# A change to a kernel

A Trainium2 kernel in Tile for eight cores. Each change is traced through the code before it is run; then its result is given, and at the end why.

## The inputs

From the reference program:

~~~python
kernel_name = 'mk_seq_preln_d1_jaxref_r8_647397'
~~~

The reference program's inputs, by name, type and shape, before any split over the cores:

~~~text
L0_attn_x: bfloat16 [1, 2048, 128]
L0_attn_W_in: bfloat16 [2564, 128]
L0_attn_dw_weight: bfloat16 [256, 4]
L0_attn_dw_bias: bfloat16 [256]
L0_attn_W_out: bfloat16 [128, 256]
L0_attn_skip: bfloat16 [256]
L0_attn_dt_bias: bfloat16 [4]
L0_attn_theta_raw: bfloat16 [4, 128]
L0_attn_k_raw: bfloat16 [4, 128]
L0_ffn_router_w: bfloat16 [128, 8]
L0_ffn_router_b: bfloat16 [8]
L0_ffn_sw1: bfloat16 [128, 256]
L0_ffn_sb1: bfloat16 [256]
L0_ffn_sw2: bfloat16 [256, 128]
L0_ffn_sb2: bfloat16 [128]
L0_ffn_rw1: bfloat16 [8, 128, 256]
L0_ffn_rb1: bfloat16 [8, 256]
L0_ffn_rw2: bfloat16 [8, 256, 128]
L0_ffn_rb2: bfloat16 [8, 128]
~~~

## The kernel

This version passes the check below. Parts that the changes do not touch are left out, as marked.

~~~python
import numpy as np
import ml_dtypes
import concourse.bass as bass
from concourse import mybir
BF = mybir.dt.bfloat16
H = mybir.dt.float16
F32 = mybir.dt.float32
AF = mybir.ActivationFunctionType
OP = mybir.AluOpType
HB = 0.2
DT_MIN, DT_MAX = 0.0001, 0.1
K_MAX = 0.5
LN_EPS = 1e-5
L2_EPS = 1e-8
NT = 16
NC = 32
NG = 4
def input_shard_spec():
    hd = ("core_a", "core_b")
    return {
        "L0_attn_dw_weight": (hd, None),
        "L0_attn_dw_bias": (hd,),
        "L0_attn_skip": (hd,),
        "L0_attn_dt_bias": (hd,),
        "L0_attn_theta_raw": (hd, "hbm"),
        "L0_attn_k_raw": (hd, "hbm"),
    }
def _consts():
    t = np.arange(128)
    c2, half, tau = t // 64, (t // 32) % 2, t % 32
# ... lines 31 to 47 left out
def kernel(tc, ins, outs):
    nc = tc.nc
    V, S, P, T = nc.vector, nc.scalar, nc.gpsimd, nc.tensor
# ... lines 51 to 57 left out
    with tc.sbuf_pool(name="sb", bufs=1) as sb, \
            tc.sbuf_pool(name="wk", bufs=2) as wk, \
            tc.tile_pool(name="pmm", bufs=3, space=bass.MemoryType.PSUM) as pmm, \
            tc.tile_pool(name="pe_", bufs=2, space=bass.MemoryType.PSUM) as pe_, \
            tc.tile_pool(name="pz", bufs=2, space=bass.MemoryType.PSUM) as pz, \
            tc.tile_pool(name="po", bufs=1, space=bass.MemoryType.PSUM) as po:
        def mm_tile(shape, dt=F32, nm="mm"):
            return pmm.tile(shape, dt, tag="mm", name=nm)
        def sc_tile(shape, dt=F32, nm="sc"):
            return pe_.tile(shape, dt, tag="e", name=nm)
        def z_tile(shape, dt=F32, nm="z"):
            return pz.tile(shape, dt, tag="z", name=nm)
        def o_tile(shape, dt=F32, nm="o"):
            return po.tile(shape, dt, tag="o", name=nm)
        def tsc(eng, o, a, s1, op0=OP.mult, s2=None, op1=None):
            if s2 is None:
                eng.tensor_scalar(out=o, in0=a, scalar1=s1, scalar2=None, op0=op0)
            else:
                eng.tensor_scalar(out=o, in0=a, scalar1=s1, scalar2=s2, op0=op0, op1=op1)
        def tt(eng, o, a, b, op=OP.mult):
            eng.tensor_tensor(out=o, in0=a, in1=b, op=op)
        def stt(eng, o, a, s, b, op0=OP.mult, op1=OP.add):
            eng.scalar_tensor_tensor(out=o, in0=a, scalar=s, in1=b, op0=op0, op1=op1)
        ms = tc.manual_schedule(engines={mybir.EngineType.PE, mybir.EngineType.Activation, mybir.EngineType.DVE, mybir.EngineType.Pool})
        ms.__enter__()
        W = g["W_in"]
        apid = nc.scalar.partition_id()
        ahead = apid // 2
        wdt = sb.tile([128, 1], BF, name="wdt")
        nc.scalar.dma_start(out=wdt[:], in_=W[bass.ds(512 + ahead, 1), :].rearrange("o d -> d o"))
        S.preload_act_table_set("natural_log_exp_and_others")
        cb = sb.tile([128, 128], BF, name="cb")
        nc.sync.dma_start(out=cb[:], in_=cb_d[:, :])
        idb = cb[:, :]
        xin = sb.tile([128, NT, 128], BF, name="xin")
# ... lines 93 to 95 left out
        tk = sb.tile([128, 2, 64], BF, name="tk")
        P.dma_start(out=tk[:, 0, :], in_=g["theta_raw"][0].partition_broadcast(128))
        P.dma_start(out=tk[:, 1, :], in_=g["k_raw"][0].partition_broadcast(128))
        cf = sb.tile([128, 256], F32, name="cf")
        nc.sync.dma_start(out=cf[:], in_=cf_d[:, :])
        dtb = sb.tile([128, 1], BF, name="dtb")
        nc.sync.dma_start(out=dtb[:], in_=g["dt_bias"][:].partition_broadcast(128))
        ch = sb.tile([128, 448], H, name="ch")
# ... lines 104 to 110 left out
        idh = ch[:, 0:128]
# ... lines 112 to 118 left out
        wxn = sb.tile([64, 128], BF, name="wxn")
        P.dma_start(out=wxn[:], in_=W[bass.ds(256 + head * 64, 64), :])
        wbc = sb.tile([128, 4, 128], BF, name="wbc")
        P.dma_start(out=wbc[:], in_=W[bass.ds(516 + head * 512, 512), :].rearrange("(g n) d -> n g d", n=128))
        dww = sb.tile([64, 4], BF, name="dww")
# ... lines 124 to 127 left out
        wn = sb.tile([64, 4, 128], BF, name="wn")
        for gi in range(4):
            nc.sync.dma_start(out=wn[:, gi, :], in_=W[bass.ds(516 + shead * 512 + snh * 64 + gi * 128, 64), :])
        dwb = sb.tile([1, 64], BF, name="dwb")
        nc.sync.dma_start(out=dwb[:], in_=g["dw_bias"][:].unsqueeze(0))
        skb = sb.tile([128, 64], BF, name="skb")
        nc.sync.dma_start(out=skb[:], in_=g["skip"][:].partition_broadcast(128))
        wzn = sb.tile([128, 2, 128], BF, name="wzn")
        nc.sync.dma_start(out=wzn[:], in_=W[0:256, :].rearrange("(k p) d -> p k d", p=128))
        won = sb.tile([128, 256], BF, name="won")
        nc.sync.dma_start(out=won[:], in_=g["W_out"][:, :])
        b1n = sb.tile([9, 256], BF, name="b1n")
        ones = sb.tile([128, 128], BF, name="ones")
        V.memset(ones[:], 1.0)
        ebase = sb.tile([128, 8], F32, name="ebase")
        V.memset(ebase[:], float(np.e))
        nhalf = sb.tile([128, 2], F32, name="nhalf")
        V.memset(nhalf[:], -0.5)
        XT = sb.tile([128, 4 + 2048], H, name="XT")
        V.memset(XT[:, 0:4], 0.0)
        U = sb.tile([128, NT, 2, 64], H, name="U")
        QTb = [sb.tile([128, 4, 3, 64], H, name=f"QTb{i}") for i in range(3)]
        E = sb.tile([64, 33, 33], F32, name="E")
        V.memset(E[:], 0.0)
        V.memset(E[:, :, 0:1], 1.0)
        FSf = [sb.tile([128, 8, 68], H, name=f"FSf{i}") for i in range(NG)]
        FSg = [sb.tile([128, 8, 68], H, name=f"FSg{i}") for i in range(NG)]
# ... lines 155 to 157 left out
        WT = sb.tile([128, 9, 128], H, name="WT")
        FG = sb.tile([128, 2, 33], F32, name="FG")
# ... lines 160 to 162 left out
        cc = sb.tile([128, 7], F32, name="cc")
        dt2 = sb.tile([128, 2, 4, NT], H, name="dt2")
        dsq = sb.tile([128, NT], F32, name="dsq")
        ek = sb.tile([128, 2, 64], F32, name="ek")
        akr = sb.tile([128, 64], F32, name="akr")
        akh = sb.tile([128, 64], H, name="akh")
        RR = sb.tile([128, NT, 64], H, name="RR")
        cps = z_tile([128, 8], F32, "cps")
        dps = z_tile([128, 16], F32, "dps")
        xr = sb.tile([128, 2048], BF, name="xr")
        def raw(q):
            tp = mm_tile([128, 4, 128], BF, "tr")
            for j in range(4):
                T.transpose(tp[:, j, :], xin[:, 4 * q + j, :], idb)
            S.copy(xr[:, 512 * q:512 * q + 512], tp[:].rearrange("p a b -> p (a b)"))
        def dtmm(q):
            for j in range(4):
                k = 4 * q + j
                T.matmul(dps[:, k:k + 1], xr[:, 128 * k:128 * k + 128], wdt[:], start=True, stop=True)
        st = sb.tile([128, NT, 6], F32, name="st")
        mean = sb.tile([128, NT], F32, name="mean")
        rstd = sb.tile([128, NT], F32, name="rstd")
        xn = sb.tile([128, NT, 128], H, name="xn")
        nsw = sb.tile([128, 2], F32, name="nsw")
        lna = sb.tile([128, NT], F32, name="lna")
        lnb = sb.tile([128, NT], F32, name="lnb")
        def lnstat(lo, hi):
            sl = slice(lo, hi)
            me, mo = st[:, sl, 1], st[:, sl, 4]
            ve, vo = st[:, sl, 2], st[:, sl, 5]
            tt(V, lna[:, sl], me, mo, OP.subtract)
            tt(V, lnb[:, sl], ve, vo, OP.add)
            stt(V, lna[:, sl], lna[:, sl], 0.25, lna[:, sl], OP.mult, OP.mult)
            tsc(V, lnb[:, sl], lnb[:, sl], 1.0 / 128, OP.mult, LN_EPS, OP.add)
            tt(V, mean[:, sl], me, mo, OP.add)
            tt(V, lnb[:, sl], lnb[:, sl], lna[:, sl], OP.add)
            tsc(V, mean[:, sl], mean[:, sl], 0.5)
            S.activation(lnb[:, sl], lnb[:, sl], AF.Ln)
            S.activation(rstd[:, sl], lnb[:, sl], AF.Exp, scale=-0.5)
        def xn_dve(k):
            tsc(V, xn[:, k, :], xin[:, k, :], mean[:, k:k + 1], OP.subtract, rstd[:, k:k + 1], OP.mult)
        def xt_T(q):
            tp = sc_tile([128, 4, 128], H, "tp")
            for j in range(4):
                T.transpose(tp[:, j, :], xn[:, 4 * q + j, :], idh)
            return tp
        def xt_copy(q, tp):
            S.copy(XT[:, 4 + 512 * q:516 + 512 * q], tp[:].rearrange("p a b -> p (a b)"))
        wnh = sb.tile([64, 4, 128], H, name="wnh")
        By, Bv, Cy, Cv = (wnh[:, i, :] for i in range(4))
        wxh = sb.tile([64, 128], H, name="wxh")
        dwf = sb.tile([64, 4], F32, name="dwf")
        DG = sb.tile([64, 10, 64], H, name="DG")
        dwbh = sb.tile([1, 64], BF, name="dwbh")
        skh = sb.tile([128, 64], F32, name="skh")
        P.memset(DG[:, 9, :], 0.0)
        P.tensor_copy(out=wxh[:], in_=wxn[:])
        P.tensor_copy(out=dwf[:], in_=dww[:])
        tt(P, DG[:, 5:9, :], id64.unsqueeze(1).to_broadcast([64, 4, 64]), dwf[:].unsqueeze(2).to_broadcast([64, 4, 64]))
        jk = o_tile([128, 512], F32, "jk")
        def keep_warm(n):
            for _ in range(n):
                T.matmul(jk[:, 0:256], idb, xr[:, 0:256], start=True, stop=True, skip_group_check=True)
        raw(0)
        T.matmul(cps[:, 6:7], ones[:], wdt[:], start=True, stop=True, skip_group_check=True)
        raw(1)
        S.activation(ek[:], tk[:], AF.Exp, scale=-1.0)
        S.activation(ek[:], ek[:], AF.Ln, bias=1.0)
        for k in range(8):
            V.bn_stats(out=st[:, k, :], in_=xin[:, k, :])
        raw(2)
        for k in range(8, 12):
            V.bn_stats(out=st[:, k, :], in_=xin[:, k, :])
        raw(3)
        for k in range(12, 16):
            V.bn_stats(out=st[:, k, :], in_=xin[:, k, :])
        S.copy(nsw[:, 1:2], dtb[:])
        S.activation(nsw[:, 0:1], cps[:, 6:7], AF.Copy, scale=-1.0)
        lnstat(0, 16)
# ... lines 242 to 244 left out
        nmr = sb.tile([128, 2], F32, name="nmr")
# ... lines 246 to 249 left out
        P.tensor_copy(out=wnh[:], in_=wn[:])
        P.tensor_copy(out=dwbh[:], in_=dwb[:])
        dt = sb.tile([128, NT], F32, name="dt")
        GR = sb.tile([128, 2, 128], H, name="GR")
        stt(V, dt[:], mean[:], nsw[:, 0:1], dps[:])
        xn_dve(0)
        tt(V, dt[:], dt[:], rstd[:])
        xn_dve(1)
        tsc(V, dt[:], dt[:], nsw[:, 1:2], OP.add, 20.0, OP.min)
        S.activation(dt[:], dt[:], AF.Exp)
        S.activation(dt[:], dt[:], AF.Ln, bias=1.0)
# ... lines 261 to 272 left out
        for o in (0, 64):
            S.activation(akr[o:o + 32, :], ek[o:o + 32, 1, :], AF.Copy, scale=K_MAX)
            S.activation(akr[o + 32:o + 64, :], ek[o + 32:o + 64, 0, :], AF.Square, scale=float(np.pi))
        S.copy(GR[:], gp[:])
        P.tensor_copy(out=akh[:], in_=akr[:])
        tt(P, akh[64:128, :], akr[64:128, :], akh[64:128, :], OP.subtract)
        tt(P, RR[:], akh[:].unsqueeze(1).to_broadcast([128, NT, 64]), mk16.unsqueeze(2).to_broadcast([128, NT, 64]))
        dl = sb.tile([128, 2, NT, 2], F32, name="dl")
        xn_dve(4)
        for hf in range(2):
            tt(V, dl[:, hf, :, :], dt[:].unsqueeze(2).to_broadcast([128, NT, 2]),
               selm[:, hf, :].unsqueeze(1).to_broadcast([128, NT, 2]))
        dcp = z_tile([64, 32], F32, "dcp")
        T.matmul(dcp[:], dl[:].rearrange("p a b c -> p (a b c)"), selr, start=True, stop=True)
        for i in range(2):
            T.matmul(cps[64 * i:64 * i + 64, 0:6], akr[0:64, :], selc[0:64, 6 * i:6 * i + 6], start=True, stop=True, skip_group_check=True)
        keep_warm(2)
        xt_copy(0, tp0)
        S.copy(cc[:, 0:6], cps[:, 0:6])
        cA, ck, cnA, cnk, ccd, cco = (cc[:, i:i + 1] for i in range(6))
        tsc(P, cc[64:128, 5:6], cc[64:128, 5:6], 0.0, OP.mult, -1.0, OP.add)
        rho = sb.tile([64, 32], F32, name="rho")
        pf = sb.tile([64, 32], F32, name="pf")
        om = sb.tile([64, 32], F32, name="om")
        dth = sb.tile([128, NT], H, name="dth")
        V.tensor_copy(out=dth[:], in_=dt[:])
        tt(V, dsq[:], dt[:], dt[:])
        V.tensor_copy(out=dt2[:, 0, 0, :], in_=dt[:])
        xn_dve(5)
        V.tensor_copy(out=dt2[:, 0, 2, :], in_=dsq[:])
        tsc(V, om[:], dcp[:], -1.0 / HB, OP.mult, 1.0, OP.add)
        xn_dve(6)
        V.reciprocal(out=rho[:], in_=om[:])
        V.tensor_tensor_scan(out=pf[:], data0=om[:], data1=om[:], initial=1.0, op0=OP.mult, op1=OP.bypass)
        tsc(V, rho[:], rho[:], -1.0, OP.add)
        tS = sb.tile([128, 2, 2], F32, name="tS")
        tP = sb.tile([128, 2, 2, 16], F32, name="tP")
        def tables(eng):
            m = 1
            while m <= 16:
                eng.tensor_copy(out=tS[:, :, 0], in_=FG[:, :, m])
                tsc(eng, tS[:, 0, 1:2], FG[:, 1, m:m + 1], cnA)
                tsc(eng, tS[:, 1, 1:2], FG[:, 1, m:m + 1], cnk, OP.mult, FG[:, 0, m:m + 1], OP.add)
                tt(eng, tP[:, :, :, 0:m], FG[:, :, 1:m + 1].unsqueeze(1).to_broadcast([128, 2, 2, m]),
                   tS[:].unsqueeze(3).to_broadcast([128, 2, 2, m]))
                tt(eng, FG[:, :, m + 1:2 * m + 1], tP[:, :, 0, 0:m], tP[:, :, 1, 0:m], OP.add)
                m *= 2
        dA, dnA, dnk, dnkA, dn1 = (DG[:, i, :] for i in range(5))
# ... lines 321 to 328 left out
            ([(By, dz)], [(By, dA)]),
            ([(By, dA)], [(By, dnkA)]),
            ([(By, dnA)], [(By, dz)]),
        ]
        WXT = sb.tile([128, 4, 64], H, name="WXT")
        XDT = sb.tile([128, 2048], H, name="XDT")
        u = sb.tile([128, NT, 64], H, name="u")
        nrm = sb.tile([128, 2, NT], F32, name="nrm")
        scu = sb.tile([128, NT], F32, name="scu")
        sku = sb.tile([128, NT, 64], F32, name="sku")
        LD2 = sb.tile([128, NT, 64], H, name="LD2")
        IVs = [sb.tile([128, 8, 2, 32], H, name=f"IV{i}") for i in range(NG)]
        WZT = sb.tile([128, 256], BF, name="WZT")
        WOT = sb.tile([128, 2, 128], BF, name="WOT")
        XTo = sb.tile([128, 256], H, name="XTo")
        sz = sb.tile([128, 2, 256], H, name="sz")
        b1T = sb.tile([128, 2, 9], F32, name="b1T")
        PP = sb.tile([64, 33, 33], H, name="PP")
        PTs = sb.tile([33, NC, 2, 32], H, name="PTs")
        TTT = sb.tile([33, 2, 128], H, name="TTT")
        dtT = sb.tile([128, 128], H, name="dtT")
        nps = o_tile([128, 2, NT], F32, "nps")
        POOL_EN = (1, 3)
        ens, yps = {}, {}
        pairs = [(q, i) for q in range(4) for i in range(2)]
        def yp_mm(x):
            q, i = pairs[x]
            yp = (z_tile if x in (2, 7) else mm_tile)([128, 512], F32, "yp")
            T.matmul(yp[:], GR[:, i, :], XT[:, 4 + 512 * q:516 + 512 * q], start=True, stop=True)
            yps[x] = yp
            if x in POOL_EN:
                yc = wk.tile([128, 512], H, name="yc", bufs=3)
                S.copy(yc[:], yp[:])
                yps[x] = yc
        def en_mul(x, h=None):
            q, i = pairs[x]
            if not h:
                ens[x] = wk.tile([128, 512], H, name="en", bufs=8)
            en = ens[x]
            lo, hi = (0, 512) if h is None else (256 * h, 256 * h + 256)
            tt(P if x in POOL_EN else V, en[:, lo:hi], yps[x][:, lo:hi], XT[:, 4 + 512 * q + lo:4 + 512 * q + hi])
        def en_mm(x):
            q, i = pairs[x]
            for j in range(4):
                k = 4 * q + j
                T.matmul(nps[:, i, k:k + 1], ens[x][:, 128 * j:128 * j + 128], ones[:, 0:1], start=True, stop=True, skip_group_check=True)
        def ld(q):
            ldp = mm_tile([128, 4, 64], F32, "ldp")
            T.matmul(ldp[:], dtT[:], RR[:, 4 * q:4 * q + 4, :], start=True, stop=True)
            S.activation(LD2[:, 4 * q:4 * q + 4, :], ldp[:], AF.Ln, bias=1.0)
        def iv(gi):
            lp = sc_tile([128, 4, 128], F32, "lp")
            for j in range(4):
                k = 4 * gi + j
                for a in range(2):
                    T.matmul(lp[64 * a:64 * a + 64, j, :], LD2[:, k, :], trih, start=True, stop=True, skip_group_check=True)
            S.activation(IVs[gi][:].rearrange("p c a t -> p (c a t)"), lp[:].rearrange("p a b -> p (a b)"), AF.Exp, scale=-1.0)
        def weights(k0):
            ks = list(range(k0, min(k0 + 4, 9)))
            wp = sc_tile([128, 4, 128], F32, "wp")
            for k in ks:
                for h2 in range(2):
                    ts_ = terms[k][h2]
                    for n, (src, dg) in enumerate(ts_):
                        T.matmul(wp[:, k - k0, 64 * h2:64 * h2 + 64], src, dg, start=(n == 0), stop=(n == len(ts_) - 1), skip_group_check=True)
            S.copy(WT[:, k0:k0 + len(ks), :], wp[:, 0:len(ks), :])
        def xdt(q, eng):
            bc = (sc_tile if eng is P else mm_tile)([128, 4, 128], F32, "bc")
            for j in range(4):
                k = 4 * q + j
                T.matmul(bc[:, j, :], dth[:, k:k + 1].to_broadcast([128, 128]), idh, start=True, stop=True)
            src = bc
            if eng is P:
                src = wk.tile([128, 4, 128], H, name="bcs", bufs=3)
                S.copy(src[:], bc[:])
            def mul(lo=0, hi=512):
                tt(eng, XDT[:, 512 * q + lo:512 * q + hi], src[:].rearrange("p a b -> p (a b)")[:, lo:hi], XT[:, 4 + 512 * q + lo:4 + 512 * q + hi])
            return mul
        def conv(q, pieces=1):
            up = mm_tile([128, 8, 64], F32, "up")
            T.matmul(up[:], ones[0:1, 0:128], dwbh[:].unsqueeze(1).to_broadcast([1, 8, 64]), start=True, stop=False, skip_group_check=True)
            for k in range(8):
                tk0 = 4 + 128 * (8 * q + k)
                for j in range(4):
                    T.matmul(up[:, k, :], XT[:, tk0 - 3 + j:tk0 - 3 + j + 128], WXT[:, j, :], start=False, stop=(j == 3), skip_group_check=True)
                if k < 7 and (k + 1) % (8 // pieces) == 0:
                    yield
            S.activation(u[:, 8 * q:8 * q + 8, :], up[:], AF.Silu)
            yield
        def umul(eng, lo, hi):
            for c2 in range(2):
                ps = slice(64 * c2, 64 * c2 + 64)
                tt(eng, U[ps, lo:hi, c2, :], u[ps, lo:hi], scu[ps, lo:hi].unsqueeze(2).to_broadcast([64, hi - lo, 64]))
        def skmul(q):
            tt(P, sku[:, 8 * q:8 * q + 8], u[:, 8 * q:8 * q + 8], skh[:].unsqueeze(1).to_broadcast([128, 8, 64]))
        def inputs(gi):
            t0 = 512 * gi
            xs = XT[:, 4 + t0:516 + t0]
            xds = XDT[:, t0:t0 + 512]
            return xs, xds, *(v.rearrange("p (c a t) -> p c a t", c=8, a=2) for v in (xs, xds))
        def k_pa(gi):
            xs, xds, _, _ = inputs(gi)
            pa = mm_tile([128, 8, 2, 32], F32, "pa")
            paf = pa[:].rearrange("p c a t -> p (c a t)")
            T.matmul(paf, WT[:, 6, :], xds, start=True, stop=False)
            T.matmul(paf, WT[:, 0, :], xs, start=False, stop=True)
            return pa
        def k_pb(gi):
            _, _, xs4, xds4 = inputs(gi)
            pb = mm_tile([128, 8, 2, 32], F32, "pb")
            T.matmul(pb[:, :, 0, :], WT[:, 8, :], xds4[:, :, 0, :], start=True, stop=False, skip_group_check=True)
            T.matmul(pb[:, :, 1, :], WT[:, 7, :], xds4[:, :, 1, :], start=False, stop=False, skip_group_check=True)
            T.matmul(pb[:, :, 0, :], WT[:, 2, :], xs4[:, :, 0, :], start=False, stop=False, skip_group_check=True)
            T.matmul(pb[:, :, 1, :], WT[:, 1, :], xs4[:, :, 1, :], start=False, stop=True, skip_group_check=True)
            return pb
        def q_pa(gi):
            xs, _, _, _ = inputs(gi)
            pa = mm_tile([128, 8, 2, 32], F32, "pa")
            T.matmul(pa[:].rearrange("p c a t -> p (c a t)"), WT[:, 3, :], xs, start=True, stop=True)
            return pa
        def q_pb(gi):
            _, _, xs4, _ = inputs(gi)
            pb = mm_tile([128, 8, 2, 32], F32, "pb")
            T.matmul(pb[:, :, 0, :], WT[:, 4, :], xs4[:, :, 0, :], start=True, stop=False, skip_group_check=True)
            T.matmul(pb[:, :, 1, :], WT[:, 5, :], xs4[:, :, 1, :], start=False, stop=True, skip_group_check=True)
            return pb
        k0ab = []
        xown = sb.tile([128, 2, 128], BF, name="xown")
        w1 = sb.tile([128, 9, 256], BF, name="w1")
        w2 = sb.tile([128, 9, 2, 128], BF, name="w2")
        b2 = sb.tile([8, 128], BF, name="b2")
        b2s = sb.tile([1, 128], BF, name="b2s")
        rw = sb.tile([128, 8], BF, name="rw")
        rb = sb.tile([1, 8], BF, name="rb")
# ... lines 463 to 475 left out
        def fill():
# ... lines 477 to 498 left out
            dtp = z_tile([128, 128], H, "dtp")
            T.transpose(dtp[:], dt2[:].rearrange("p a b k -> p (a b k)"), idh)
            S.copy(dtT[:], dtp[:])
            yield
            en_mul(0, 0)
# ... lines 504 to 554 left out
            yield
            tsc(V, nrm[:], nps[:], 0.0, OP.max, L2_EPS, OP.add)
            S.activation(nrm[:], nrm[:], AF.Ln)
            S.activation(nrm[:], nrm[:], AF.Exp, scale=-0.5)
            iv(3)
            S.preload_act_table_set("silu_and_others")
# ... lines 561 to 564 left out
            yield
            tt(V, scu[:], dt[:], nrm[:, 0, :])
            k0ab.extend([k_pa(0), k_pb(0)])
            yield
            tsc(V, nrm[:, 1, :], nrm[:, 1, :], 16.0)
            yield
            yield
        tt(P, DG[:, 0:1, :], id64.unsqueeze(1), cc[0:64, 0:1].unsqueeze(2).to_broadcast([64, 1, 64]))
        tt(P, DG[:, 1:3, :], id64.unsqueeze(1).to_broadcast([64, 2, 64]), cc[0:64, 2:4].unsqueeze(2).to_broadcast([64, 2, 64]))
        tsc(P, cc[:, 6:7], cc[:, 0:1], cnk)
        tt(P, DG[:, 3:4, :], id64.unsqueeze(1), cc[0:64, 6:7].unsqueeze(2).to_broadcast([64, 1, 64]))
        tsc(P, DG[:, 4, :], id64, -1.0)
        xn_dve(7)
        tp1 = xt_T(1)
        xt_copy(1, tp1)
        xp = z_tile([128, 4, 64], F32, "xp")
        for j in range(4):
            T.matmul(xp[:, j, :], wxh[:], DG[:, 5 + j, :], start=True, stop=True)
        S.copy(WXT[:], xp[:])
        fl = fill()
        batches = {8: (1, 9), 16: (9, 17), 24: (17, 25), 28: (25, 29)}
        def scale(lo, hi):
            n = hi - lo
            tt(V, PP[:, lo:hi, :], E[:, lo:hi, :], pf[:, lo - 1:hi - 1].unsqueeze(2).to_broadcast([64, n, 33]))
        def emm(lo, hi):
            n = hi - lo
            ept = sc_tile([33, 8, 64], H, "ept")
            for i in range(lo, hi):
                T.transpose(ept[:, i - lo, :], PP[:, i, :], id64)
            S.copy(PTs[:, :, 1, lo - 1:hi - 1], ept[:, 0:n, 32:64].rearrange("p s c -> p c s"))
            S.copy(PTs[:, :, 0, 33 - hi:33 - lo].rearrange("p c s -> p s c")[:, ::-1, :], ept[:, 0:n, 0:32])
        for i in range(1, 33):
            stt(V, E[:, i, 1:i + 1], E[:, i - 1, 0:i], rho[:, i - 1:i], E[:, i - 1, 1:i + 1])
            next(fl, None)
            if i in batches:
                scale(*batches[i])
            if i in (10, 18, 25):
                emm(*{10: (1, 9), 18: (9, 17), 25: (17, 25)}[i])
            if i == 29:
                emm(25, 29)
        for _ in fl:
            pass
        scale(29, 33)
        ttp = sc_tile([33, 2, 128], F32, "ttp")
        for j in range(2):
            T.transpose(ttp[:, j, :], FG[:, j, :], idf)
        S.copy(TTT[:], ttp[:])
        EP = sb.tile([33, 64], H, name="EP")
        epl = z_tile([33, 64], H, "epl")
        T.transpose(epl[:], PP[:, 32, :], id64)
        V.tensor_copy(out=EP[:], in_=epl[:])
        emm(29, 33)
        ep = z_tile([128, 2, 2, 32], F32, "ep")
        for fi in range(2):
            T.matmul(ep[:, fi, :, :].rearrange("p a c -> p (a c)"), TTT[:, fi, :], EP[:], start=True, stop=True, skip_group_check=True)
        ef = sb.tile([128, 2, 2, 32], F32, name="ef")
        V.tensor_copy(out=ef[:], in_=ep[:])
        f1, g1 = ef[:, 0, 1, 0:31], ef[:, 1, 1, 0:31]
        f2, g2 = ef[:, 0, 0, 1:32], ef[:, 1, 0, 1:32]
        t_ = sb.tile([128, 10, 31], F32, name="t_")
        Fp, Gp, m1, m2, m3, m4, de, rd, ro, rr = (t_[:, i, :] for i in range(10))
        SC = sb.tile([128, 31, 2], F32, name="SC")
        PSI = [sb.tile([128, 8, 2, 64], H, name=f"PSI{i}") for i in range(4)]
        def mkpsi(i, lo, hi, eng):
            n = hi - lo
            tt(eng, PSI[i][:, lo:hi], eeh.unsqueeze(1).unsqueeze(1).to_broadcast([128, n, 2, 64]),
               SC[:, 8 * i + lo:8 * i + hi, :].unsqueeze(3).to_broadcast([128, n, 2, 64]))
        def trans():
            tt(V, m2, g1, g2)
            tt(V, m1, f1, f2)
            tt(V, m3, f1, g2)
            tt(V, m4, g1, f2)
            stt(V, Fp, m2, cnA, m1)
            tt(V, m3, m3, m4, OP.add)
            stt(V, Gp, m2, cnk, m3)
            tt(V, m4, Fp, Fp)
            tsc(V, m1, Gp, cA)
            tsc(V, ro, Gp, cco)
            stt(V, m1, Fp, cnk, m1)
            stt(V, rd, Gp, ccd, Fp)
            tt(V, m1, m1, Gp)
            yield
            tt(V, de, m1, m4, OP.add)
            V.reciprocal(out=rr, in_=de)
            for lo, a, b in ((0, rd, ro), (64, ro, rd)):
                sl = slice(lo, lo + 64)
                tt(V, SC[sl, :, 0], a[sl], rr[sl])
                tt(V, SC[sl, :, 1], b[sl], rr[sl])
# ... lines 653 to 655 left out
        O = sb.tile([128, NT, 64], H, name="O")
        KTs, QTs, KNs, STs = {}, {}, {}, {}
        def psi(c):
            return PSI[c // 8][:, c % 8, :, :].rearrange("p a b -> p (a b)")
        def field(gi, fi, tile_fn):
            fp = tile_fn([128, 8, 2, 32], F32, "fp")
            T.matmul(fp[:].rearrange("p c a t -> p (c a t)"), TTT[:, fi, :],
                     PTs[:, 8 * gi:8 * gi + 8, :, :].rearrange("p c a t -> p (c a t)"), start=True, stop=True)
            S.copy((FSf, FSg)[fi][gi][:].rearrange("p c (a t) -> p c a t", a=2)[:, :, :, 0:32], fp[:])
        def view(FS, off):
            return FS[:, :, 0:66].rearrange("p c (a t) -> p c a t", a=2)[:, :, :, off:off + 32]
        def prod1(gi, which, pa):
            p1 = wk.tile([128, 8, 2, 32], H, name="p1", bufs=3)
            tt(V, p1[:], pa[:], view(FSf[gi], which))
            return p1
        def prod2(gi, which, pb, p1, eng):
            if which == 0:
                KT = wk.tile([128, 8, 2, 32], H, name="KT", bufs=3)
                dst = KT[:].rearrange("p (j c) a t -> p j c (a t)", j=4)
                KTs[gi] = KT
            else:
                dst = QTb[gi % 3][:, :, 0:3:2, :]
                QTs[gi] = QTb[gi % 3]
            p2 = wk.tile([128, 8, 2, 32], H, name="p2", bufs=3)
            tt(V, p2[:], pb[:], view(FSg[gi], which))
            tt(eng, dst, p1[:].rearrange("p (j c) a t -> p j c (a t)", j=4), p2[:].rearrange("p (j c) a t -> p j c (a t)", j=4), OP.add)
        def ivmul(gi, which):
            iv_ = IVs[gi][:, :, which, :]
            if which == 0:
                dst = KTs[gi][:, :, 0, :]
            else:
                dst = QTs[gi][:, :, 0:3:2, 32:64]
                iv_ = iv_.rearrange("p (j c) t -> p j c t", j=4)
            tt(V, dst, dst, iv_)
        def kn(gi):
            KTf = KTs[gi][:].rearrange("p c a t -> p (c a t)")
            KN = wk.tile([128, 4, 128], H, name="KN")
            if gi == NG - 1:
                P.memset(KN[64:128, 3], 0.0)
            for lo, hi in ((0, 2), (2, 4)) if gi == 0 else ((0, 4),):
                kp = sc_tile([128, 4, 128], F32, "kp")
                for j in range(lo, hi):
                    for c2 in range(2):
                        c = 8 * gi + 2 * j + c2
                        if c < NC - 1:
                            T.matmul(kp[64 * c2:64 * c2 + 64, j, :], KTf[:, 128 * j + 64 * c2:128 * j + 64 * c2 + 64], psi(c), start=True, stop=True, skip_group_check=True)
                if hi < 4 or gi < NG - 1:
                    S.activation(KN[:, lo:hi], kp[:, lo:hi], AF.Copy, scale=1.0 / 16)
                else:
                    S.activation(KN[:, 0:3], kp[:, 0:3], AF.Copy, scale=1.0 / 16)
                    S.activation(KN[0:64, 3], kp[0:64, 3], AF.Copy, scale=1.0 / 16)
            KNs[gi] = KN
        def scores(gi):
            KTf = KTs[gi][:].rearrange("p c a t -> p (c a t)")
            sp = sc_tile([128, 4, 128], F32, "sp")
            for j in range(4):
                T.matmul(sp[:, j, :], KTf[:, 128 * j:128 * j + 128], QTs[gi][:, j, 0:3:2, :], start=True, stop=True)
            ST = wk.tile([128, 4, 128], H, name="ST")
            tt(V, ST[:], sp[:], cmask.unsqueeze(1).to_broadcast([128, 4, 128]))
            STs[gi] = ST
        zb = {}
        def zstep(c):
            if c == NC - 1:
                return
            gi, k, c2 = c // 8, c // 2, c % 2
            zt_ = z_tile([128, 512], F32, "zps")
            zp = zt_[:, 0:64]
            T.matmul(zp, KNs[gi][:, k % 4, :], U[:, k, c2, :], start=True, stop=(c == 0), skip_group_check=True)
            if c > 0:
                n = 256 if c < 12 else 128
                T.matmul(zt_[:, 256:256 + n], idh, XT[:, 0:n], start=False, stop=False, skip_group_check=True)
                T.matmul(zp, psi(c), zb[c][:], start=False, stop=True, skip_group_check=True)
            zn = wk.tile([128, 64], H, tag="zb", bufs=12, name="zb")
            S.copy(zn[:], zp)
            zb[c + 1] = zn
        def ostep(k):
            gi, j = k // 4, k % 4
            op_ = o_tile([128, 64], F32, "op_")
            for c2 in range(2):
                T.matmul(op_[:], STs[gi][:, j, :], U[:, k, c2, :], start=(c2 == 0), stop=False, skip_group_check=True)
            for c2 in range(2):
                if 2 * k + c2 > 0:
                    T.matmul(op_[:], QTs[gi][:, j, c2:c2 + 2, :].rearrange("p b t -> p (b t)"), zb[2 * k + c2][:], start=False, stop=(c2 == 1), skip_group_check=True)
            stt(V, O[:, k, :], op_[:], nrm[:, 1, k:k + 1], sku[:, k, :])
        for i in range(3):
            P.memset(QTb[i][:, :, 1, :], 0.0)
        P.memset(U[64:128, :, 0, :], 0.0)
        P.memset(U[0:64, :, 1, :], 0.0)
        field(0, 0, mm_tile)
        field(0, 1, sc_tile)
        xdt(1, P)()
        xdt(2, P)()
        next(conv(0))
        tr = trans()
        next(tr)
        p1 = prod1(0, 0, k0ab[0])
        next(tr)
        prod2(0, 0, k0ab[1], p1, V)
        ivmul(0, 0)
        umul(V, 0, 4)
        q0a = q_pa(0)
        q0b = q_pb(0)
        jk3 = o_tile([128, 512], F32, "jk3")
        for _ in range(2):
            T.matmul(jk3[:, 0:256], idh, XT[:, 0:256], start=True, stop=True, skip_group_check=True)
        kn(0)
        umul(P, 4, 8)
# ... lines 763 to 766 left out
        ivmul(0, 1)
        def gate_in():
            zt = mm_tile([128, 4, 128], BF, "zt")
            for i in range(2):
                T.transpose(zt[:, i, :], wzn[:, i, :], idb)
                T.transpose(zt[:, 2 + i, :], won[:, 128 * i:128 * i + 128], idb)
            S.copy(WZT[:], zt[:, 0:2, :].rearrange("p a b -> p (a b)"))
            S.copy(WOT[:], zt[:, 2:4, :])
        def gate():
            zgp = mm_tile([128, 2, 256], F32, "zgp")
            for i in range(2):
                T.matmul(zgp[:, i, :], WZT[:, 128 * i:128 * i + 128], XTo[:], start=True, stop=True)
            S.activation(sz[:], zgp[:], AF.Silu)
        def biases():
            bp = mm_tile([128, 2, 10], BF, "bp")
            for i in range(2):
                T.transpose(bp[:, i, 0:9], b1n[:, 128 * i:128 * i + 128], idb[0:9, 0:9])
            S.copy(b1T[:], bp[:, :, 0:9])
        def work():
            kab = {}
            def head(gi):
                field(gi, 0, mm_tile)
                mkpsi(gi, 0, 4, P)
                yield
                field(gi, 1, mm_tile)
                mkpsi(gi, 4, 8 if gi < NG - 1 else 7, P)
                yield
            def k1(gi):
                pa = k_pa(gi)
                yield
                pb = k_pb(gi)
                kab[gi] = pb, prod1(gi, 0, pa)
                yield
            extra = iter(())
            def more():
                next(extra, None)
            yield from head(1)
            scores(0)
            yield
            yield from k1(1)
            for gi in range(1, NG):
                if gi == 2:
                    extra = conv(1, 4)
                a = q_pa(gi)
                prod2(gi, 0, *kab[gi], V)
                ivmul(gi, 0)
                more()
                yield
                b = q_pb(gi)
                p1 = prod1(gi, 1, a)
                more()
                yield
                if gi + 1 < NG:
                    h_ = head(gi + 1)
                    next(h_)
                prod2(gi, 1, b, p1, V)
                ivmul(gi, 1)
                more()
                yield
                if gi + 1 < NG:
                    next(h_)
                more()
                if gi == 2:
                    umul(P, 8, 16)
                    skmul(1)
                yield
                kn(gi)
                yield
                if gi + 1 < NG:
                    kk = k1(gi + 1)
                    next(kk)
                else:
                    gate_in()
                yield
                scores(gi)
                yield
                if gi + 1 < NG:
                    next(kk)
                else:
                    gate()
                yield
            biases()
            yield
        wkr = work()
        for k in range(NT):
            for c in (2 * k, 2 * k + 1):
                while c // 8 not in KNs:
                    next(wkr)
                zstep(c)
                next(wkr, None)
            while k // 4 not in STs:
                next(wkr)
            ostep(k)
            if k < 4:
                next(wkr, None)
        S.preload_act_table_set("gelu_and_others")
        ms.__exit__(None, None, None)
        REC = sb.tile([128, 8, 2, 64], H, name="REC")
        with tc.collective(replica_groups=groups, shared_outs=[REC[:]], sems=1) as ccx:
            (recv,) = ccx.sems
            inc = ccx.remote_dma_broadcast_einops(
                REC[:].rearrange("p r k c -> p r (k c)"), O[:].rearrange("p k c -> p (k c)"), remote_sem=recv,
                rearrange="R p (S m) -> S p R m")
            ccx.wait_inc(recv, inc, acquire=[REC[:]])
        ms = tc.manual_schedule(engines={mybir.EngineType.PE, mybir.EngineType.Activation, mybir.EngineType.DVE, mybir.EngineType.Pool})
        ms.__enter__()
        jk2 = o_tile([128, 512], F32, "jk2")
        def keep_warm2(n):
            for _ in range(n):
                T.matmul(jk2[:], idh, XT[:, 0:512], start=True, stop=True, skip_group_check=True)
        keep_warm2(2)
        yT = sb.tile([128, 2, 256], H, name="yT")
        yps = []
        for i in range(2):
            yp = sc_tile([128, 2, 128], F32, "ytp")
            for k in range(2):
                for nh_ in range(2):
                    for hb in range(2):
                        T.matmul(yp[64 * hb:64 * hb + 64, k, :], REC[:, 4 * i + 2 * hb + nh_, k, :], idh, start=(nh_ == 0), stop=(nh_ == 1), skip_group_check=True)
            yps.append(yp)
        x1 = sb.tile([128, 2, 128], F32, name="x1")
        st2 = sb.tile([128, 2, 6], F32, name="st2")
        mv = sb.tile([128, 2, 2], F32, name="mv")
        rs2 = sb.tile([128, 2], F32, name="rs2")
        xn2 = sb.tile([128, 2, 128], H, name="xn2")
        x2T = sb.tile([128, 256], H, name="x2T")
# ... lines 893 to 897 left out
        for k in range(2):
            tt(V, x1[:, k, :], ap_[k][:], xown[:, k, :], OP.add)
        for k in range(2):
            V.bn_stats(out=st2[:, k, :], in_=x1[:, k, :])
        for k in range(2):
            V.bn_aggr(out=mv[:, k, :], in_=st2[:, k, :])
        tsc(V, rs2[:], mv[:, :, 1], LN_EPS, OP.add)
        tt(P, rs2[:], rs2[:], nhalf[:, 0:2], OP.pow)
        keep_warm2(7)
        x2p = sc_tile([128, 2, 128], H, "x2p")
        for k in range(2):
            tsc(V, xn2[:, k, :], x1[:, k, :], mv[:, k, 0:1], OP.subtract, rs2[:, k:k + 1], OP.mult)
            T.transpose(x2p[:, k, :], xn2[:, k, :], idh)
        V.tensor_copy(out=x2T[:], in_=x2p[:].rearrange("p a b -> p (a b)"))
        h1 = sb.tile([128, 9, 2, 256], H, name="h1")
        seq = [8, 0, 1, 2, 3, 4, 5, 6, 7]
        hps = {}
        def up_mm(e):
            hp = mm_tile([128, 2, 256], F32, "hp")
            for hh in range(2):
                T.matmul(hp[:, hh, :], w1[:, e, 128 * hh:128 * hh + 128], x2T[:], start=True, stop=True)
            hps[e] = hp
        def up_act(e):
            for hh in range(2):
                S.activation(h1[:, e, hh, :], hps[e][:, hh, :], AF.Gelu, bias=b1T[:, hh, e:e + 1])
        up_mm(8)
        rp = z_tile([128, 2, 8], F32, "rp")
        for k in range(2):
            T.matmul(rp[:, k, :], x2T[:, 128 * k:128 * k + 128], rw[:], start=True, stop=False)
            T.matmul(rp[:, k, :], ones[0:1, 0:128], rb[:], start=False, stop=True)
        lg = sb.tile([128, 2, 8], F32, name="lg")
        top = sb.tile([128, 2, 8], F32, name="top")
        nmx = sb.tile([128, 2], F32, name="nmx")
        th = sb.tile([128, 2, 8], F32, name="th")
        den = sb.tile([128, 2, 8], F32, name="den")
        ex = sb.tile([128, 2, 8], F32, name="ex")
        msk = sb.tile([128, 2, 8], F32, name="msk")
        sm = sb.tile([128, 2], F32, name="sm")
        wt = sb.tile([128, 2, 8], F32, name="wt")
        wtb = sb.tile([128, 2, 8], H, name="wtb")
        V.tensor_copy(out=lg[:], in_=rp[:])
# ... lines 939 to 946 left out
        up_act(0)
        tt(V, msk[:], lg[:], top[:, :, 1:2].to_broadcast([128, 2, 8]), OP.is_ge)
        tsc(V, den[:], th[:], -1.0, OP.mult, 1.0, OP.add)
        tsc(V, ex[:], th[:], 1.0, OP.add)
        V.reciprocal(out=den[:], in_=den[:])
        tt(V, ex[:], ex[:], den[:])
        V.reduce_sum(out=sm[:], in_=ex[:], axis=mybir.AxisListType.X)
        tt(V, ex[:], ex[:], msk[:])
        V.reciprocal(out=sm[:], in_=sm[:])
        tt(V, wt[:], ex[:], sm[:].unsqueeze(2).to_broadcast([128, 2, 8]))
        V.tensor_copy(out=wtb[:], in_=wt[:])
        fsh = z_tile([128, 2, 128], F32, "fsh")
        for k in range(2):
            ts = slice(128 * k, 128 * k + 128)
            T.matmul(fsh[:, k, :], ones[0:1, 0:128], b2s[:], start=(k == 0), stop=False, skip_group_check=True)
            for hh in range(2):
                T.matmul(fsh[:, k, :], h1[:, 8, hh, ts], w2[:, 8, hh, :], start=False, stop=False, skip_group_check=True)
        yo = sb.tile([128, 2, 128], BF, name="yo")
        wtT = sb.tile([8, 256], H, name="wtT")
        pes = {}
        def down(e):
            pe = sc_tile([128, 2, 128], F32, "pe")
            for hh in range(2):
                for k in range(2):
                    T.matmul(pe[:, k, :], h1[:, e, hh, 128 * k:128 * k + 128], w2[:, e, hh, :], start=(hh == 0 and k == 0), stop=(hh == 1), skip_group_check=True)
            for k in range(2):
                dst = yo[:, k, :] if e == 7 else x1[:, k, :]
                stt(V, dst, pe[:, k, :], wt[:, k, e:e + 1], x1[:, k, :])
# ... lines 975 to 989 left out
        EV = sb.tile([128, 8, 256], BF, name="EV")
# ... lines 991 to 999 left out
~~~

## The check

Each version is built for the chip and then run in the instruction-level simulator with its race detector on. The run must end, and the outputs must be finite and agree with the reference within bounds. A version can fail by a data race, a semaphore race, a deadlock, NaN or inf, wrong values, a read of memory that it has not written, or a refusal by the build. The simulator fills memory that was never written with NaN and refuses most reads of bytes that still belong to an earlier tile. Tile gives a tile its slot at its first write; tiles of one tag take their slots in the order in which the code first writes them, while other ready work may be reordered; a deadlock over slots is found when the kernel is built. The race detector takes semaphore waits and drains, with what follows from them, as order. Queue order serves between TensorE's matmuls and transposes, except in the row-tile case below; on another engine it does not order a compute instruction's write after an earlier compute instruction's read, whatever the distance. It also counts as data races, when nothing orders them, two engines on one PSUM bank and 32-partition quadrant, reads included; two matmuls from different row tiles of one tiling mode into one bank and quadrant; and two Pool instructions in which different Q7 cores both read or both write the same 16 partitions, the cores being counted from each operand's start partition. A wait on an engine's compute instruction covers its earlier compute instructions. Most reads of SBUF or PSUM bytes last written under another tensor's name are refused, padding included.

## Change 1, to the kernel above

~~~diff
--- before.py
+++ after.py
@@ -215,7 +215,11 @@
         DG = sb.tile([64, 10, 64], H, name="DG")
         dwbh = sb.tile([1, 64], BF, name="dwbh")
         skh = sb.tile([128, 64], F32, name="skh")
+        PTs = sb.tile([128, NC, 2, 32], H, name="PTs")
+        TTT = sb.tile([128, 2, 128], H, name="TTT")
         P.memset(DG[:, 9, :], 0.0)
+        P.memset(TTT[:], 0.0)
+        P.memset(PTs[:], 0.0)
         P.tensor_copy(out=wxh[:], in_=wxn[:])
         P.tensor_copy(out=dwf[:], in_=dww[:])
         tt(P, DG[:, 5:9, :], id64.unsqueeze(1).to_broadcast([64, 4, 64]), dwf[:].unsqueeze(2).to_broadcast([64, 4, 64]))
@@ -344,8 +348,6 @@
         sz = sb.tile([128, 2, 256], H, name="sz")
         b1T = sb.tile([128, 2, 9], F32, name="b1T")
         PP = sb.tile([64, 33, 33], H, name="PP")
-        PTs = sb.tile([33, NC, 2, 32], H, name="PTs")
-        TTT = sb.tile([33, 2, 128], H, name="TTT")
         dtT = sb.tile([128, 128], H, name="dtT")
         nps = o_tile([128, 2, NT], F32, "nps")
         POOL_EN = (1, 3)
@@ -591,8 +593,8 @@
             ept = sc_tile([33, 8, 64], H, "ept")
             for i in range(lo, hi):
                 T.transpose(ept[:, i - lo, :], PP[:, i, :], id64)
-            S.copy(PTs[:, :, 1, lo - 1:hi - 1], ept[:, 0:n, 32:64].rearrange("p s c -> p c s"))
-            S.copy(PTs[:, :, 0, 33 - hi:33 - lo].rearrange("p c s -> p s c")[:, ::-1, :], ept[:, 0:n, 0:32])
+            S.copy(PTs[0:33, :, 1, lo - 1:hi - 1], ept[:, 0:n, 32:64].rearrange("p s c -> p c s"))
+            S.copy(PTs[0:33, :, 0, 33 - hi:33 - lo].rearrange("p c s -> p s c")[:, ::-1, :], ept[:, 0:n, 0:32])
         for i in range(1, 33):
             stt(V, E[:, i, 1:i + 1], E[:, i - 1, 0:i], rho[:, i - 1:i], E[:, i - 1, 1:i + 1])
             next(fl, None)
@@ -608,7 +610,10 @@
         ttp = sc_tile([33, 2, 128], F32, "ttp")
         for j in range(2):
             T.transpose(ttp[:, j, :], FG[:, j, :], idf)
-        S.copy(TTT[:], ttp[:])
+        S.copy(TTT[0:33], ttp[:])
+        jk4 = o_tile([128, 512], F32, "jk4")
+        for _ in range(3):
+            T.matmul(jk4[:, 0:256], idh, XT[:, 0:256], start=True, stop=True, skip_group_check=True)
         EP = sb.tile([33, 64], H, name="EP")
         epl = z_tile([33, 64], H, "epl")
         T.transpose(epl[:], PP[:, 32, :], id64)
@@ -616,7 +621,7 @@
         emm(29, 33)
         ep = z_tile([128, 2, 2, 32], F32, "ep")
         for fi in range(2):
-            T.matmul(ep[:, fi, :, :].rearrange("p a c -> p (a c)"), TTT[:, fi, :], EP[:], start=True, stop=True, skip_group_check=True)
+            T.matmul(ep[:, fi, :, :].rearrange("p a c -> p (a c)"), TTT[0:33, fi, :], EP[:], start=True, stop=True, skip_group_check=True)
         ef = sb.tile([128, 2, 2, 32], F32, name="ef")
         V.tensor_copy(out=ef[:], in_=ep[:])
         f1, g1 = ef[:, 0, 1, 0:31], ef[:, 1, 1, 0:31]
@@ -722,25 +727,28 @@
             zp = zt_[:, 0:64]
             T.matmul(zp, KNs[gi][:, k % 4, :], U[:, k, c2, :], start=True, stop=(c == 0), skip_group_check=True)
             if c > 0:
-                n = 256 if c < 12 else 128
+                n = 256 if c < 8 else 128
                 T.matmul(zt_[:, 256:256 + n], idh, XT[:, 0:n], start=False, stop=False, skip_group_check=True)
                 T.matmul(zp, psi(c), zb[c][:], start=False, stop=True, skip_group_check=True)
             zn = wk.tile([128, 64], H, tag="zb", bufs=12, name="zb")
             S.copy(zn[:], zp)
             zb[c + 1] = zn
+        ops = {}
         def ostep(k):
             gi, j = k // 4, k % 4
-            op_ = o_tile([128, 64], F32, "op_")
+            if gi not in ops:
+                ops[gi] = o_tile([128, 4, 64], F32, "op_")
+            op_ = ops[gi][:, j, :]
             for c2 in range(2):
-                T.matmul(op_[:], STs[gi][:, j, :], U[:, k, c2, :], start=(c2 == 0), stop=False, skip_group_check=True)
+                T.matmul(op_, STs[gi][:, j, :], U[:, k, c2, :], start=(c2 == 0), stop=False, skip_group_check=True)
             for c2 in range(2):
                 if 2 * k + c2 > 0:
-                    T.matmul(op_[:], QTs[gi][:, j, c2:c2 + 2, :].rearrange("p b t -> p (b t)"), zb[2 * k + c2][:], start=False, stop=(c2 == 1), skip_group_check=True)
-            stt(V, O[:, k, :], op_[:], nrm[:, 1, k:k + 1], sku[:, k, :])
-        for i in range(3):
-            P.memset(QTb[i][:, :, 1, :], 0.0)
-        P.memset(U[64:128, :, 0, :], 0.0)
-        P.memset(U[0:64, :, 1, :], 0.0)
+                    T.matmul(op_, QTs[gi][:, j, c2:c2 + 2, :].rearrange("p b t -> p (b t)"), zb[2 * k + c2][:], start=False, stop=(c2 == 1), skip_group_check=True)
+        def oscale(gi, lo=0, hi=4):
+            ks = slice(4 * gi + lo, 4 * gi + hi)
+            tmp = wk.tile([128, 4, 64], F32, name="otmp")
+            tt(V, tmp[:, lo:hi], ops[gi][:, lo:hi], nrm[:, 1, ks].unsqueeze(2).to_broadcast([128, hi - lo, 64]))
+            tt(V, O[:, ks, :], tmp[:, lo:hi], sku[:, ks, :], OP.add)
         field(0, 0, mm_tile)
         field(0, 1, sc_tile)
         xdt(1, P)()
@@ -848,17 +856,28 @@
             biases()
             yield
         wkr = work()
+        LAG = 2
+        done = 0
+        def outs_to(n):
+            nonlocal done
+            while done < n:
+                while done // 4 not in STs:
+                    next(wkr)
+                ostep(done)
+                done += 1
+                if done % 4 == 0:
+                    oscale(done // 4 - 1)
         for k in range(NT):
             for c in (2 * k, 2 * k + 1):
                 while c // 8 not in KNs:
                     next(wkr)
                 zstep(c)
                 next(wkr, None)
-            while k // 4 not in STs:
-                next(wkr)
-            ostep(k)
+            outs_to(k + 1 - (LAG if k < 13 else NT - 1 - k))
             if k < 4:
                 next(wkr, None)
+        for _ in wkr:
+            pass
         S.preload_act_table_set("gelu_and_others")
         ms.__exit__(None, None, None)
         REC = sb.tile([128, 8, 2, 64], H, name="REC")
~~~

### Trace

1. Hunks in order.
 - Hunk 1: `PTs` and `TTT` become 128-partition tiles in `sb`, declared earlier. Two Pool memsets zero them whole.
 - Hunk 2: the old 33-partition declarations go.
 - Hunk 3: the two `S.copy` calls in `emm` write `PTs[0:33, ...]`.
 - Hunk 4: the copy writes `TTT[0:33]`. Three filler matmuls go into a new `jk4`, tag "o", pool `po` (bufs=1).
 - Hunk 5: the `ep` matmul reads `TTT[0:33, fi, :]`.
 - Hunk 6: the filler width in `zstep` switches at c=8. `op_` becomes one [128,4,64] PSUM tile per group. The scaling moves to `oscale` with a new `wk` tile `otmp`. Five Pool memsets are removed, over the middle block of each `QTb[i]` and the two off halves of `U`.
 - Hunk 7: `ostep` lags by up to two and `wkr` is drained after the loop.

2. `PTs` and `TTT`: does widening cost space or expose unwritten rows? Bytes per partition are unchanged: 32*2*32*2 = 4096 for `PTs` and 2*128*2 = 512 for `TTT`. A 33-partition tile already reserved those bytes on all 128 partitions. `field` now contracts over 128 partitions of both. Rows 33 to 127 hold the memset zeros, and rows 0 to 32 are overwritten by `emm` and the `TTT` copy. The memset precedes the copies in program order under the same tile names, so Tile adds the Pool-to-ACT wait. 0*0 adds nothing to the sums. The `ep` matmul pairs 33 rows of `TTT` with the 33-row `EP`, so its contraction sizes match. Sound.

3. `jk4`: can the "o" slot deadlock? The order of first writes in that tag is `jk`, `nps`, `jk4`, `jk3`, `op_` of group 0. The printed reader of `nps` is `tsc(V, nrm[:], nps[:], ...)` inside `fill`, and `for _ in fl: pass` exhausts `fill` before `jk4`. The width is 256 fp32, within a bank. The operands `idh` and `XT[:, 0:256]` were written long before. No cycle here.

4. `zstep` filler: c=8 to 11 now write columns 256 to 383 instead of 256 to 511. Those columns are never read; `S.copy(zn[:], zp)` reads 0 to 63. The filler has `start=False`, so it leaves the written-bits of `zp` set by the preceding `start=True` matmul. Harmless.

5. `op_` per group: [128,4,64] fp32 is 1024 bytes, one bank. The first matmul for each j has `start=True`, which clears the written-bits of the whole bank. The Trainium skill's PSUM page says that this clears bits, not data. Group j-1 had issued all its matmuls before group j starts, and TensorE writes land in issue order, so no open group is cut. `oscale(gi)` reads after all four. The `ops[gi+1]` tile is first written after `oscale(gi)` has been emitted, so its slot wait is satisfiable and no engine shares the bank meanwhile.

6. `LAG`: does a lagged `ostep` meet a recycled buffer? The yields of `work` are counted as calls to `next(wkr)`: `scores(0)` is call 3, `kn(1)` 10, `scores(1)` 12, `prod2(2,1)` 16, `umul(P, 8, 16)` 17, `kn(2)` 18, `scores(2)` 20, `prod2(3,1)` 24, `kn(3)` 26, `scores(3)` 28, `biases` 30.
 - k=0 takes calls 1 to 3 and `outs_to(-1)` does nothing. k=1 takes 4 to 6, k=2 takes 7 to 9 with `ostep(0)`, and k=3 takes 10 to 12 with `ostep(1)`.
 - k=4 takes 13 and 14 with `ostep(2)`. k=5 takes 15 and 16, then `ostep(3)` and `oscale(0)`.
 - k=7 takes 19 and 20. `scores(2)` needs the slot of `STs[0]` (bufs=2), whose last reader `ostep(3)` was emitted at k=5.
 - k=9 takes 23 and 24. `prod2(3,1)` overwrites `QTb[0]`, last read by `ostep(3)`. Then `ostep(7)` and `oscale(1)` follow.
 - k=11 takes 27 and 28. `scores(3)` needs the slot of `STs[1]`, last read at k=9.
 - k=12 reaches `outs_to(11)`, k=13 `outs_to(12)`, k=14 `outs_to(14)`, k=15 `outs_to(16)`. All sixteen run.
 Each recycled slot is freed by an instruction emitted earlier, so no slot cycle appears.

7. `zb` has bufs=12. `zstep(c)` writes `zb[c+1]` into the slot of `zb[c-11]`. At c=23 (k=11) that is `zb[12]`, last read by `ostep(6)` at k=8. At c=30 (k=15) it is `zb[19]`, read by `ostep(9)` at k=11. `KN` has bufs=2: `kn(2)` at k=6 needs `KNs[0]`, last read by `zstep(7)` at k=3. These close.

8. `oscale`: `tmp` is [128,4,64] fp32, 1 KiB in two slots, so `wk` grows by 2 KiB; the full total cannot be formed with lines left out. The first product has one PSUM input and one SBUF broadcast; the second has two SBUF inputs starting at partition 0. The shapes are [128,4,64] throughout. Legal, and every part of `tmp` is written before it is read.

9. The removed memsets on `U`: who else writes `U[64:128, :, 0, :]` and `U[0:64, :, 1, :]`? The tile is `sb.tile([128, NT, 2, 64], H, name="U")`. Its printed writer is `tt(eng, U[ps, lo:hi, c2, :], ...)` with `ps = slice(64 * c2, 64 * c2 + 64)`. For c2=0 it fills partitions 0 to 63 and for c2=1 partitions 64 to 127. The off halves are left alone. The added memsets cover only `TTT` and `PTs`. The hunk offsets (+4, +2, +2, +5, +5, +8) account for each printed hunk, so the memsets were not moved elsewhere before the last one.

10. The first reader is `zstep(0)`: `T.matmul(zp, KNs[gi][:, k % 4, :], U[:, k, c2, :], ...)`, with k=0 and c2=0. It contracts over all 128 partitions, so rows 64 to 127 of `U[:, 0, 0, :]` enter. They were never written and hold NaN. NaN times any `KN` value is NaN, so the whole of `zp` is NaN. `S.copy(zn[:], zp)` puts it into `zb[1]`, and `psi(c)` carries it to each later state. `ostep(0)` reads `U[:, 0, c2, :]` as well, so `op_` and `O` turn NaN.

11. `QTb[i][:, :, 1, :]` has the same gap. `prod2` writes `QTb[gi % 3][:, :, 0:3:2, :]`, blocks 0 and 2, and `ivmul` touches the same blocks. `ostep` reads `QTs[gi][:, j, c2:c2 + 2, :]`, which includes block 1 for both c2. Its stationary columns are NaN, so half the output partitions are NaN for every k>0.

12. Could unseen lines hold other memsets of these regions? Lines 155 to 157, 653 to 655 and 763 to 766 are not printed, and nothing printed suggests a second writer. Such a writer would have made the removed memsets redundant.

13. Weighing: slots, lag, banks and shapes close. The removed zero fill is certain on every schedule and is met at the first `zstep`. `U` sits in a bufs=1 pool with its own name, so its bytes are no earlier tile's; they are the NaN fill, not a refused stale read. The forecast is NaN arising in the state chain and reaching `O`; a report as an unwritten read is the nearest alternative.

Verdict before the run: it produces NaN or inf (chance of passing: 4 in 100).

### Result

The version read memory that it had not written, or went out of bounds.

~~~text
concourse.bass_interp.WorkerFailure: Worker process crashed during simulation: 1 (exit code 1), 2 (exit code 1), 3 (exit code 1), 4 (exit code 1), 5 (exit code 1), 6 (exit code 1), 7 (exit code 1), 8 (exit code 1)
Worker 1 raised RuntimeError: Attempt to read data for sbuf tensor U_167 (id: 26) accessed memory that's partially uninitialized
(The other workers' errors are in this exception's `raised`, and on stderr.)
~~~

## Trying a fix

Steps 9 and 10 found it: `U_167`, reported "partially uninitialized", is the tile `U`, whose zeroed off halves lost their two `P.memset` lines; worker 1 stops at the read instead of carrying NaN. Step 11's `QTb` gap is the same slip. Both fills must return ahead of every reader.

~~~diff
--- before.py
+++ after.py
@@ -750,4 +750,8 @@
             tt(V, tmp[:, lo:hi], ops[gi][:, lo:hi], nrm[:, 1, ks].unsqueeze(2).to_broadcast([128, hi - lo, 64]))
             tt(V, O[:, ks, :], tmp[:, lo:hi], sku[:, ks, :], OP.add)
+        for i in range(3):
+            P.memset(QTb[i][:, :, 1, :], 0.0)
+        P.memset(U[64:128, :, 0, :], 0.0)
+        P.memset(U[0:64, :, 1, :], 0.0)
         field(0, 0, mm_tile)
         field(0, 1, sc_tile)
~~~

The five fills write every part of `U` and `QTb` that `umul` and `prod2` skip, and nothing printed overwrites them. They stand where the passing kernel had them, so they add no tile, slot or new Pool order. The remaining risk is a fault that the early stop hid in the lagged `ostep`, the grouped `op_` bank, `otmp` or the widened `PTs` and `TTT`; recounting the calls, slots and written-bits shows none. Chance of passing: 92 in 100.

The patched version passed the check.

The run confirms that the five restored fills cure the fault with the rest of the change kept; the patched version was not run on a chip. No run tested the `QTb` fills alone. The patch gives up only the removal of the memsets and adds no order beyond that of the kernel before the change. By the printed code the fills could also stand among the early Pool memsets, beside that of `TTT`, since both tiles are declared before it; that placing was not run.

## Why change 1 failed

The rule that decides the case comes from the check: a version can fail by a read of memory that it has not written, and the run shows that the partly unwritten `U` is refused at once. The matmul of `zstep(0)` is likely the reader, as the first printed read of `U`. Before the change the memsets supplied the zeros, which are terms of its sum.

A chip would be harmed too (not run): the code sums leftover bytes of those rows, weighted by `KN`, into every state.

The trace in hindsight. The trace found the right cause but not the failure kind: NaN was forecast and the simulator refused the read. Steps 9 and 10 decided it, by finding the unwritten halves of `U` and the matmul that takes them in.

Step 10, "puts it into `zb[1]`" and "so `op_` and `O` turn NaN", and step 13's forecast, "NaN arising in the state chain and reaching `O`", did not come about: the read itself was refused. Step 13's "they are the NaN fill, not a refused stale read" holds as to the bytes, which no earlier tile owned; it missed that a read of never-written bytes is refused too, though it named that report as "the nearest alternative".

Step 11, "half the output partitions are NaN for every k>0", is false: c2=0 puts block 1 on partitions 64 to 127 and c2=1 puts it on 0 to 63, so all 128 would be hit; half is right for k=0. The patched version restores those `QTb` memsets.

The result settles step 12's doubt about unseen writers for `U`, not for `QTb`. Step 6's call counts recount correctly, and the passing run bears out its order.

To carry over. When a change deletes a memset, list which bytes the remaining writers cover and compare them with the full operand of each reader, here a 128-partition contraction over halves; a matmul's partly unwritten operand is refused at the read, before NaN can spread.
